# Six-layer stack: expert feed-forward, attention, routed expert attention and selective scan

A Trainium2 kernel in raw Bass, and a series of changes to it. Each change is traced through the code, then its result is given.

The kernel runs six layers over eight sequences, with one program each for the scalar, tensor, pool and vector engines, joined only by semaphores and by `layer_end` after every layer. In each layer, on the tensor and vector engines at least, `overlapped` or `overlapped3` runs `main` for batch b while pieces of the generator `front` for batch b + 1 are fed to it, mostly by `step` at listed slots. In the scan layer the tensor engine spreads B and C rows into PSUM, the scalar engine copies B into `Bs` and makes `dA`, the pool engine makes `dB`, and the vector engine runs the recurrence and multiplies by C. The tensor engine then sums the products over sixteen states. Counts are compared through `seen`, and the rings of four (`dA`, `dB`, `hs`, `hc`, `Bs`) are reused only behind waits on the reader's count.

## The inputs

The reference program's inputs, by name, type and shape:

~~~text
L0_attn_x: float32 [8, 512, 128]
L0_attn_wavelengths: float32 [128]
L0_attn_phase_bias: float32 [128]
L0_attn_Wq: float32 [128, 128]
L0_attn_bq: float32 [128]
L0_attn_Wk: float32 [128, 128]
L0_attn_bk: float32 [128]
L0_attn_Wv: float32 [128, 128]
L0_attn_bv: float32 [128]
L0_attn_Wo: float32 [128, 128]
L0_attn_bo: float32 [128]
L0_ffn_gate_w: float32 [8, 128]
L0_ffn_expert_w: float32 [8, 128, 128]
L1_attn_W_in: float32 [128, 512]
L1_attn_K_conv: float32 [4, 1, 256]
L1_attn_b_conv: float32 [256]
L1_attn_W_x: float32 [128, 96]
L1_attn_W_dt: float32 [64, 256]
L1_attn_b_dt: float32 [256]
L1_attn_A_log: float32 [256, 16]
L1_attn_D: float32 [256]
L1_attn_W_out: float32 [256, 128]
L1_attn_b_out: float32 [128]
L1_ffn_sim_matrix: float32 [128, 16]
L1_ffn_gates: float32 [16]
L1_ffn_q_proj: float32 [16, 128, 64]
L1_ffn_k_proj: float32 [16, 128, 64]
L1_ffn_v_proj: float32 [16, 128, 64]
L1_ffn_o_proj: float32 [16, 64, 128]
~~~

## The kernel

This version passes the check below. Parts that the changes do not touch are left out, as marked.

~~~python
from contextlib import ExitStack
import math
import numpy as np
import concourse.bass as bass
from concourse import mybir
F32 = mybir.dt.float32
BF16 = mybir.dt.bfloat16
ALU = mybir.AluOpType
ACT = mybir.ActivationFunctionType
AX = mybir.AxisListType.X
P = 128
NB = 8
L = 512
NT = L // P
E1 = 8
E2 = 16
HD = 64
NS = 16
DI = 256
NH = DI // P
DR = 64
W3 = 96
EPS = 1e-5
TINY = 1e-24
LOW = -3.0e38
ROUND = 1.5 * 2.0 ** 23
TURN = float(np.nextafter(np.float32(2 * math.pi), np.float32(0)))
HEAD = 64
LEAD = 3
RING = 4
LINKS_FFN, LINKS_ATT, LINKS_MIX, LINKS_SCAN = 26, 12, 40, 22
def seen(count):
    return count + HEAD
PAIRS = E2 // 2
def experts_at(r, b):
    base = 2 * NB * E1 + r * NB * (E2 + PAIRS)
    return base if isinstance(b, int) and b == 0 else b * (E2 + PAIRS) + (base - PAIRS)
def pairs_at(r, b):
    after = experts_at(r, b + 1) + E2
    return after - E2 if isinstance(b, int) and b == NB - 1 else after
def step(steps, slot, at):
    if slot in at:
        next(steps, None)
def finish(steps):
    for _ in steps:
        pass
def overlapped(eng, front, main, chain=None, links=0):
    finish(front(0, 0))
    with eng.Fori(0, NB // 2 - 1) as i:
        if chain:
            chain.enter(i, 2 * links)
        for par in range(2):
            main(2 * i + par, par, front(2 * i + (par + 1), 1 - par))
        if chain:
            chain.leave(NB // 2 - 1, 2 * links)
    main(NB - 2, 0, front(NB - 1, 1))
    main(NB - 1, 1, iter(()))
def overlapped3(eng, front, experts, back, chain=None, links=0):
# ... lines 59 to 71 left out
    def __init__(self, eng, sem):
        self.eng, self.sem, self.before, self.inside, self.done = eng, sem, 0, 0, 0
    def link(self, instruction):
        instruction.then_inc(self.sem, 1)
        self.done += 1
        self.eng.wait_ge(self.sem, self.before + self.inside + self.done)
    def enter(self, i, links):
        self.before, self.done = self.before + self.done, 0
        self.inside = i * links
    def leave(self, times, links):
        assert self.done == links, (self.done, links)
        self.before, self.inside, self.done = self.before + times * links, 0, 0
def macaron(nc, x, wl, phase, WqT, bq, WkT, bk, Wv, bv, WoT, bo, gateT, expT, W_in, K_conv, b_conv, W_x,
            W_dt, b_dt, A_log, D, W_out, b_out, sim, gates, wqkv, wo2, out):
    with ExitStack() as ctx:
        def sb(name, shape, dt=F32):
            return ctx.enter_context(nc.sbuf_tensor(name, shape, dt))
        progress = []
        def sem(name):
            s = ctx.enter_context(nc.semaphore(name))
            progress.append(s)
            return s
        def plain(name):
            return ctx.enter_context(nc.semaphore(name))
# ... lines 96 to 120 left out
        win_sb = sb("win_sb", [P, 2 * DI])
        wx_sb = sb("wx_sb", [P, DR + 2 * NS])
        wdt_sb = sb("wdt_sb", [DR, DI])
        wout_sb = sb("wout_sb", [P, NH, P])
        kc = sb("kc", [P, NH, 4])
# ... lines 126 to 128 left out
        A = sb("A", [P, NH, NS])
# ... lines 130 to 142 left out
        wT3 = [sb(f"wT3{i}", [W3, L], BF16) for i in range(2)]
        xe = [sb(f"xe{i}", [P, L]) for i in range(RING)]
        both = sb("both", [P, 16, L])
        trn = [both[:, i, :] for i in range(2)]
# ... lines 147 to 149 left out
        PT = both[:, 12:16, :]
        vext = sb("vext", [P, NT, P + 2])
        rden = sb("rden", [P, NT])
        qk_sb = sb("qk_sb", [P, NT, P])
        v2 = sb("v2", [P, NT, 2, HD])
        qT = sb("qT", [HD, L])
        kT = sb("kT", [HD, L])
        smax = sb("smax", [P, NT])
        nmax = sb("nmax", [P, NT])
        dens = sb("dens", [P, NT])
        prob = [sb(f"prob{i}", [P, L]) for i in range(2)]
        prT = [sb(f"prT{i}", [P, L]) for i in range(2)]
        at2 = sb("at2", [P, L])
        upad = sb("upad", [P, NH, L + 4])
        cv = sb("cv", [P, NH, L])
        th = sb("th", [P, NH, L])
        u2 = [sb(f"u2{i}", [P, NH, L]) for i in range(2)]
        thr = sb("thr", [P, NH, L])
        g2 = [sb(f"g2{i}", [P, NH, L]) for i in range(2)]
        dlt = sb("dlt", [DR, L])
        az = sb("az", [P, NH, L])
        ez = sb("ez", [P, NH, L])
        lz = sb("lz", [P, NH, L])
        dt_ = [sb(f"dt{i}", [P, NH, L]) for i in range(2)]
        du = [sb(f"du{i}", [P, NH, L]) for i in range(2)]
        bc_f = sb("bc_f", [P, NT, 32])
        bc_r = sb("bc_r", [P, NT, 32])
        bc3 = sb("bc3", [P, NT, W3], BF16)
        bcT3 = [sb(f"bcT3{i}", [W3, L], BF16) for i in range(2)]
        Bs = prob + prT
        dA = [both[:, i, :] for i in range(RING)]
        dB = [both[:, RING + i, :] for i in range(RING)]
        hs = [sb(f"hs{i}", [P, L]) for i in range(RING)]
        hc = [both[:, 2 * RING + i, :] for i in range(RING)]
        yt = both[:, 12:14, :]
        yg = both[:, 14:16, :]
        xb = xe[0]
        bank = [ctx.enter_context(nc.psum_tensor(f"bank{i}", [P, L], F32)) for i in range(8)]
        x_in = plain("x_in")
        w_in = plain("w_in")
        set_pool, set_dve, set_pe, set_act = (plain(n) for n in ("set_pool", "set_dve", "set_pe", "set_act"))
        chain_dve = plain("chain_dve")
        chain_pool = plain("chain_pool")
        layer_done = plain("layer_done")
        stored = plain("stored")
        ln_var = sem("ln_var")
        ln_rstd = sem("ln_rstd")
        xn_made = sem("xn_made")
        xT_ps = sem("xT_ps")
        xT_sb = sem("xT_sb")
        nsq_made = sem("nsq_made")
        invn_made = sem("invn_made")
        lg_ps = sem("lg_ps")
        w3_made = sem("w3_made")
        wT_ps = sem("wT_ps")
        wT_sb = sem("wT_sb")
        bc_ps = sem("bc_ps")
        xe_made = sem("xe_made")
        xe_used = sem("xe_used")
# ... lines 209 to 214 left out
        qkv_sb, qkT_ps, qkT_sb, sc_ps, nmax_made, prob_made, pT_ps, pT_sb, at_ps, at_sb = (
            sem(n) for n in ("qkv_sb", "qkT_ps", "qkT_sb", "sc_ps", "nmax_made", "prob_made", "pT_ps", "pT_sb", "at_ps", "at_sb"))
        pj_ps, pj_used, u_sb, conv_made, th_made, thr_made, gates_made, ln_made, delta_made, bc_rows_ps, bc3_made, \
            bcT_ps, bcT_sb, B_ps, B_sb, C_ps, dA_made, dB_made, h_made, hc_made, hc_used, yg_made, cv_free, dlt_sb, ez_used = (
                sem(n) for n in ("pj_ps", "pj_used", "u_sb", "conv_made", "th_made", "thr_made", "gates_made",
                                 "ln_made", "delta_made", "bc_rows_ps", "bc3_made", "bcT_ps", "bcT_sb", "B_ps", "B_sb",
                                 "C_ps", "dA_made", "dB_made", "h_made", "hc_made", "hc_used", "yg_made", "cv_free",
                                 "dlt_sb", "ez_used"))
        loads = [
# ... lines 224 to 236 left out
        LOADED = 16 * len(loads)
        xr = x.rearrange("b (j p) c -> b p j c", p=P)
        outr = out.rearrange("b (j p) c -> b p j c", p=P)
        def tile(b, j):
            return xs[:, bass.ds(b * L + j * P, P)]
        def seq(b):
            return xs[:, bass.ds(b * L, L)]
        def layer_end(eng, k):
            eng.drain().then_inc(layer_done, 1)
            eng.wait_ge(layer_done, 4 * (k + 1))
# ... lines 247 to 262 left out
        def _(pool):
            chain = Chain(pool, chain_pool)
            chain.link(pool.memset(ident[:], 0.0))
            pool.affine_select(out=ident[:], in_=ident[:], compare_op=ALU.not_equal, fill=1.0, base=0,
                               pattern=[[-1, P]], channel_multiplier=1).then_inc(set_pool, 1)
            pool.memset(ones[:], 1.0).then_inc(set_pool, 1)
            pool.memset(half_neg[:], -0.5).then_inc(set_pool, 1)
            chain.link(pool.memset(causal[:], 0.0))
            pool.affine_select(out=causal[:], in_=causal[:], compare_op=ALU.is_ge, fill=LOW, base=0,
                               pattern=[[-1, P]], channel_multiplier=1).then_inc(set_pool, 1)
            chain.link(pool.memset(pick32[:], 0.0))
            for part in range(3):
                chain.link(pool.affine_select(out=pick32[:], in_=pick32[:], compare_op=ALU.not_equal, fill=1.0,
                                              base=-32 * part, pattern=[[-1, 32]], channel_multiplier=1))
            pool.iota(rev[:], pattern=[[0, NT], [-1, E2]], base=E2, channel_multiplier=0,
                      allow_small_or_imprecise_dtypes=True).then_inc(set_pool, 1)
            for m in (upad[:, :, 0:1], upad[:, :, L + 1:L + 4], w3[:], bc3[:]):
                chain.link(pool.memset(m, 0.0))
            pool.memset(vext[:, :, P:P + 2], 1.0).then_inc(set_pool, 1)
            pool.wait_ge(set_dve, 3)
            pool.wait_ge(set_pool, 6)
            pool.tensor_tensor(simn[:], simq[:], half_neg[:], ALU.pow).then_inc(set_pool, 1)
            layer_end(pool, 0)
            def rstd_of(g):
                pool.wait_ge(ln_var, seen(g + 1))
                pool.tensor_tensor(rstd[:], ve[:], half_neg[:, 0:NT], ALU.pow).then_inc(ln_rstd, 1)
            def invn_of(n):
                pool.wait_ge(nsq_made, seen(n + 1))
                pool.tensor_tensor(invn[:], nsq[:], half_neg[:, 0:NT], ALU.pow).then_inc(invn_made, 1)
            def norms(layer):
                with pool.Fori(0, NB) as b:
                    rstd_of(layer * NB + b)
                    if layer in (3, 5):
                        invn_of((layer // 4) * NB + b)
            def scan(layer):
                def front(b, par):
                    rstd_of(layer * NB + b)
                    yield
                def main(b, par, ahead):
                    pool.wait_ge(gates_made, seen(NH * (b + 1)))
                    for s in range(NS):
                        pool.wait_ge(B_sb, seen(b * NS + s + 1))
                        for h in range(NH):
                            k = NH * s + h
                            pool.wait_ge(h_made, seen(b * NS * NH + k + 1 - RING))
                            pool.tensor_tensor(dB[k % RING], du[par][:, h, :], Bs[s % RING][:], ALU.mult).then_inc(dB_made, 1)
                        step(ahead, s, (0,))
                overlapped(pool, front, main)
            for layer in range(6):
                if layer == 4:
                    scan(layer)
                else:
                    norms(layer)
                layer_end(pool, layer + 1)
        @block.scalar
        def _(act):
            act.wait_ge(w_in, LOADED)
            act.activation(sig[:], sig[:], ACT.Exp, scale=-1.0).then_inc(set_act, 1)
            act.activation(A[:], A[:], ACT.Exp).then_inc(set_act, 1)
            act.wait_ge(set_pe, 1)
            act.activation(wvo[:], bank[0][:, 0:P], ACT.Copy).then_inc(set_act, 1)
            layer_end(act, 0)
            def xT_copy(g, par, reader=None, count=None):
                act.wait_ge(xT_ps, seen(g + 1))
                if reader is not None:
                    act.wait_ge(reader, seen(count))
                act.activation(xnT[par][:], bank[0][:], ACT.Copy).then_inc(xT_sb, 1)
            def wT_copy(n, par, spreads):
                act.wait_ge(wT_ps, seen(n + 1))
                act.wait_ge(bc_ps, seen(spreads))
                act.activation(wT3[par][:], bank[1][0:W3, 0:L // 2].bitcast(BF16), ACT.Copy).then_inc(wT_sb, 1)
            def ffn(layer, r):
                with act.Fori(0, NB // 2) as i:
                    for par in range(2):
                        b = 2 * i + par
                        n = r * NB + b
                        xT_copy(layer * NB + b, par, xe_made, (n - 1) * E1)
                        act.wait_ge(ex_in, seen(n + 1))
                        act.activation(ex[:, :, 0], m2[:], ACT.Exp).then_inc(ex_out, 1)
                        wT_copy(n, par, (n - 1) * E1)
            def attention(layer):
                def front(b, par):
                    xT_copy(layer * NB + b, par, v_ps, b - 1)
                    yield
                    act.wait_ge(s_ps, seen(NT * b))
                    for k in range(4):
                        act.wait_ge(frac_made, seen(4 * b + k + 1))
                        act.activation(feat[:, k, :], frac[:, k, :], ACT.Sin, scale=TURN).then_inc(feat_made, 1)
                    yield
                def main(b, par, ahead):
                    act.wait_ge(acc_ps, seen(b))
                    for k in range(NT):
                        act.wait_ge(s_ps, seen(NT * b + k + 1))
                        act.activation(PT[:, k, :], bank[2 + k % 2][:], ACT.Exp, scale=1.0 / math.sqrt(P)).then_inc(p_made, 1)
                        step(ahead, k, (0,))
                    finish(ahead)
                overlapped(act, front, main)
            def routed(layer, r):
# ... lines 361 to 371 left out
                def back(b, par):
                    n = r * NB + b
                    act.wait_ge(qkT_ps, seen(n + 1))
                    act.activation(qT[:], bank[0][0:HD, :], ACT.Copy).then_inc(qkT_sb, 1)
                    act.activation(kT[:], bank[0][HD:P, :], ACT.Copy).then_inc(qkT_sb, 1)
                    for t in range(NT):
                        w = (t + 1) * P
                        act.wait_ge(nmax_made, seen(NT * n + t + 1))
                        act.wait_ge(pT_ps, seen(NT * n + t - 1))
                        act.activation(prob[t % 2][:, 0:w], bank[6][:, 0:w], ACT.Exp, bias=nmax[:, t:t + 1],
                                       scale=HD ** -0.5, accum_out=dens[:, t:t + 1]).then_inc(prob_made, 1)
                        act.wait_ge(pT_ps, seen(NT * n + t + 1))
                        act.wait_ge(at_ps, seen(NT * n + t - 1))
                        act.activation(prT[t % 2][:, 0:w], bank[0][:, 0:w], ACT.Copy).then_inc(pT_sb, 1)
                    act.wait_ge(at_ps, seen(NT * (n + 1)))
                    act.activation(at2[:], bank[7][:], ACT.Copy).then_inc(at_sb, 1)
                    yield
                def experts(b, par, behind, ahead):
                    finish(behind)
                    next(ahead, None)
                    act.wait_ge(xe_used, seen(experts_at(r, b) + E2))
                    for h in range(2):
                        qkv = bank[4 + h][:, 0:2 * 3 * HD].rearrange("p (j c) -> p j c", j=2)
                        act.activation(qk_sb[:, 2 * h:2 * h + 2, :], qkv[:, :, 0:P], ACT.Copy).then_inc(qkv_sb, 1)
                        for d in range(2):
                            act.activation(v2[:, 2 * h:2 * h + 2, d, :], qkv[:, :, P:3 * HD], ACT.Copy).then_inc(qkv_sb, 1)
                    finish(ahead)
                overlapped3(act, front, experts, back)
            def scan(layer):
                def front(b, par):
                    xT_copy(layer * NB + b, par, pj_ps, 7 * (b - 2) + 5)
                    yield
                    U = 7 * b
                    for h in range(NH):
                        act.wait_ge(pj_ps, seen(U + h + 1))
                        act.wait_ge(conv_made, seen(NH * b - 1 + h))
                        act.activation(upad[:, h, 1:L + 1], bank[7][:], ACT.Copy).then_inc(pj_used, 1)
                        yield
                    act.wait_ge(gates_made, seen(NH * b))
                    for h in range(NH):
                        act.wait_ge(pj_ps, seen(U + 2 + h + 1))
                        act.activation(thr[:, h, :], bank[7][:], ACT.Tanh, scale=0.5).then_inc(thr_made, 1)
                        yield
                    for h in range(NH):
                        act.wait_ge(conv_made, seen(NH * b + h + 1))
                        act.activation(th[:, h, :], cv[:, h, :], ACT.Tanh, scale=0.5).then_inc(th_made, 1)
                        if h == 0:
                            yield
                            act.wait_ge(pj_ps, seen(U + 5))
                            act.activation(dlt[:], bank[7][0:DR, :], ACT.Copy).then_inc(pj_used, 1)
                        yield
                    act.wait_ge(bcT_ps, seen(b + 1))
                    act.activation(bcT3[par][:], bank[1][0:W3, 0:L // 2].bitcast(BF16), ACT.Copy).then_inc(bcT_sb, 1)
                    yield
                    for h in range(NH):
                        act.wait_ge(pj_ps, seen(U + 5 + h + 1))
                        act.activation(az[:, h, :], bank[7][:], ACT.Abs, bias=bdt[:, h:h + 1]).then_inc(ez_used, 1)
                        act.wait_ge(ez_used, seen(4 * b + 2 * h + 1))
                        act.activation(ez[:, h, :], az[:, h, :], ACT.Exp, scale=-1.0).then_inc(ez_used, 1)
                        yield
                    act.wait_ge(ez_used, seen(4 * b + 4))
                    for h in range(NH):
                        act.activation(lz[:, h, :], ez[:, h, :], ACT.Ln, bias=1.0).then_inc(ln_made, 1)
                    yield
                def main(b, par, ahead):
                    def copy_B(s):
                        act.wait_ge(B_ps, seen(b * NS + s + 1))
                        act.wait_ge(dB_made, seen(NH * (b * NS + s + 1 - RING)))
                        act.activation(Bs[s % RING][:], bank[2][:], ACT.Copy).then_inc(B_sb, 1)
                    def exps(s):
                        for h in range(NH):
                            k = NH * s + h
                            act.wait_ge(h_made, seen(b * NS * NH + k + 1 - RING))
                            act.activation(dA[k % RING], dt_[par][:, h, :], ACT.Exp, scale=A[:, h, s:s + 1]).then_inc(dA_made, 1)
                    for s in range(LEAD):
                        copy_B(s)
                    act.wait_ge(gates_made, seen(NH * (b + 1)))
                    exps(0)
                    for s in range(NS):
                        if s + 1 < NS:
                            exps(s + 1)
                        if s + LEAD < NS:
                            copy_B(s + LEAD)
                        step(ahead, s, (2, 3, 4, 5, 7, 8, 9, 10, 11, 12, 13, 14))
                    finish(ahead)
                overlapped(act, front, main)
            for layer, work in enumerate((lambda: ffn(0, 0), lambda: attention(1), lambda: ffn(2, 1),
                                          lambda: routed(3, 0), lambda: scan(4), lambda: routed(5, 1))):
                work()
                layer_end(act, layer + 1)
        @block.tensor
        def _(pe):
            pe.wait_ge(w_in, LOADED)
            pe.matmul(bank[0][:, 0:P], wv_sb[:], wo_sb[:], start=True, stop=True).then_inc(set_pe, 1)
            pe.wait_ge(set_dve, 2)
            pe.matmul(bank[1][:, 0:P], bv_wide[:], wo_sb[:], start=True, stop=True).then_inc(set_pe, 1)
            pe.wait_ge(set_pool, 2)
            pe.matmul(bank[2][:, 0:E2], ones[:], simq[:], start=True, stop=True).then_inc(set_pe, 1)
            layer_end(pe, 0)
            def xT(g):
                pe.wait_ge(xT_sb, seen(g))
                for j in range(NT):
                    pe.wait_ge(xn_made, seen(NT * g + j + 1))
                    m = pe.transpose(bank[0][:, j * P:(j + 1) * P], xn[:, j, :], ident[:])
                m.then_inc(xT_ps, 1)
            def logits(g, n, par, w, e):
                pe.wait_ge(xT_sb, seen(g + 1))
                pe.wait_ge(wT_sb, seen(n))
                for j in range(NT):
                    m = pe.matmul(bank[1][:, j * e:(j + 1) * e], xnT[par][:, j * P:(j + 1) * P], w[:, 0:e], start=True, stop=True)
                m.then_inc(lg_ps, 1)
            def transpose3(parts, ready, count, done):
                pe.wait_ge(ready, count)
# ... lines 485 to 488 left out
            def experts(first, count, spread3, weight, banks, width, selector, beside):
                def bc(e):
                    pe.wait_ge(xe_made, seen(first + e - 1))
                    pe.matmul(bank[2 + e % 2][:], selector(e), spread3[:], start=True, stop=True).then_inc(bc_ps, 1)
                per = NT // len(banks)
                bc(0)
                for e in range(count):
# ... lines 496 to 498 left out
                    for j in range(NT):
                        m = pe.matmul(banks[j // per][:, (j % per) * width:(j % per + 1) * width],
                                      xe[e % RING][:, j * P:(j + 1) * P], weight[:, e, :],
                                      start=(e == 0 and j % per == 0), stop=(e == count - 1 and j % per == per - 1))
                    m.then_inc(xe_used, 1)
# ... lines 504 to 511 left out
            def ffn(layer, r):
                def front(b, par):
                    return routing(layer * NB + b, r * NB + b, par, gate_sb, E1)
                def main(b, par, ahead):
                    n = r * NB + b
                    pe.wait_ge(wT_sb, seen(n + 1))
                    pe.wait_ge(acc_used, seen(layer * NB + b - 1))
                    experts(n * E1, E1, wT3[par], exp_sb, [bank[7 - par]], P, lambda e: pick[:, e, :],
                            lambda e: step(ahead, e, (2, 4)))
                    finish(ahead)
                overlapped(pe, front, main)
            def attention(layer):
                def front(b, par):
                    g = layer * NB + b
                    xT(g)
                    yield
                    pe.wait_ge(xT_sb, seen(g + 1))
                    for k, w in enumerate((wq_sb, wk_sb)):
                        pe.wait_ge(turn_used, seen(2 * b - 1 + k))
                        pe.matmul(bank[4 + k][:], w[:], xnT[par][:], start=True, stop=True).then_inc(qk_ps, 1)
                    yield
                    pe.wait_ge(v_made, seen(b))
                    for j in range(NT):
                        m = pe.matmul(bank[6][:, j * P:(j + 1) * P], xnT[par][:, j * P:(j + 1) * P], wvo[:], start=True, stop=True)
                    m.then_inc(v_ps, 1)
                    yield
                def main(b, par, ahead):
                    for k in range(NT):
                        pe.wait_ge(feat_made, seen(4 * b + 4))
                        pe.wait_ge(p_made, seen(NT * b + k - 1))
                        for c in range(2):
                            m = pe.matmul(bank[2 + k % 2][:], feat[:, 2 + c, k * P:(k + 1) * P], feat[:, c, :],
                                          start=(c == 0), stop=(c == 1))
                        m.then_inc(s_ps, 1)
                        step(ahead, k, (0, 1))
                    pe.wait_ge(acc_used, seen(layer * NB + b))
                    pe.wait_ge(v_made, seen(b + 1))
                    for k in range(NT):
                        pe.wait_ge(p_made, seen(NT * b + k + 1))
                        for j in range(NT):
                            m = pe.matmul(bank[(7, 1)[j // 2]][:, (j % 2) * (P + 2):(j % 2 + 1) * (P + 2)],
                                          PT[:, k, j * P:(j + 1) * P], vext[:, k, :],
                                          start=(k == 0 and j % 2 == 0), stop=(k == NT - 1 and j % 2 == 1))
                    m.then_inc(acc_ps, 1)
                    finish(ahead)
                overlapped(pe, front, main)
            def routed(layer, r):
# ... lines 559 to 563 left out
                def back(b, par):
# ... lines 565 to 584 left out
                    for t in range(NT):
                        pe.wait_ge(prob_made, seen(NT * n + t + 1))
                        pe.wait_ge(pT_sb, seen(NT * n + t))
                        for k in range(t + 1):
                            m = pe.transpose(bank[0][:, k * P:(k + 1) * P], prob[t % 2][:, k * P:(k + 1) * P], ident[:])
                        m.then_inc(pT_ps, 1)
                        if t + 1 < NT:
# ... lines 592 to 596 left out
                        for k in range(t + 1):
                            m = pe.matmul(bank[7][:, t * P:(t + 1) * P], v2[:, k, :, :].rearrange("p a c -> p (a c)"),
                                          prT[t % 2][:, k * P:(k + 1) * P], start=(k == 0), stop=(k == t))
                        m.then_inc(at_ps, 1)
                        yield
# ... lines 602 to 605 left out
                def middle(b, par, behind, ahead):
                    pe.wait_ge(wT_sb, seen(2 * NB + r * NB + b + 1))
                    pe.wait_ge(qkv_sb, seen(6 * (r * NB + b)))
                    def beside(e):
                        step(behind, e, range(0, 13))
                        step(ahead, e, (13, 15))
                    experts(experts_at(r, b), E2, wT3[par], wqkv_sb, [bank[4], bank[5]], 3 * HD, lambda e: pick[:, e, :], beside)
                    if not (isinstance(b, int) and b == 0):
                        pairs(b - 1, 1 - par, lambda e: step(ahead, e, (6,)))
                    finish(ahead)
                def last(b, par):
# ... lines 617 to 619 left out
                overlapped3(pe, front, middle, last)
            def scan(layer):
                def front(b, par):
                    g = layer * NB + b
                    U = 7 * b
                    xT(g)
                    yield
                    pe.wait_ge(xT_sb, seen(g + 1))
                    pe.wait_ge(bcT_sb, seen(b))
                    for j in range(NT):
                        m = pe.matmul(bank[1][:, j * 32:(j + 1) * 32], xnT[par][:, j * P:(j + 1) * P], wx_sb[:, DR:DR + 32], start=True, stop=True)
                    m.then_inc(bc_rows_ps, 1)
                    pe.wait_ge(acc_used, seen(g - 1))
                    for k in range(2 * NH):
                        if k:
                            pe.wait_ge(pj_used, seen(U + k))
                        pe.matmul(bank[7][:], win_sb[:, k * P:(k + 1) * P], xnT[par][:], start=True, stop=True).then_inc(pj_ps, 1)
                        yield
                    pe.wait_ge(pj_used, seen(U + 4))
                    pe.matmul(bank[7][0:DR, :], wx_sb[:, 0:DR], xnT[par][:], start=True, stop=True).then_inc(pj_ps, 1)
                    yield
                    transpose3(bc3, bc3_made, seen(b + 1), bcT_ps)
                    yield
                    for h in range(NH):
                        pe.wait_ge(pj_used, seen(U + 5 + h))
                        pe.matmul(bank[7][:], wdt_sb[:, h * P:(h + 1) * P], dlt[:], start=True, stop=True).then_inc(pj_ps, 1)
                        yield
                def main(b, par, ahead):
                    pe.wait_ge(bcT_sb, seen(b + 1))
                    def spread_B(s):
                        pe.wait_ge(B_sb, seen(b * NS + s))
                        pe.matmul(bank[2][:], pick[:, s, :], bcT3[par][:], start=True, stop=True).then_inc(B_ps, 1)
                    def spread_C(s):
                        pe.wait_ge(hc_made, seen(NH * (b * NS + s - 1)))
                        pe.matmul(bank[(3, 6)[s % 2]][:], pick[:, NS + s, :], bcT3[par][:], start=True, stop=True).then_inc(C_ps, 1)
                    for s in range(LEAD):
                        spread_B(s)
                    spread_C(0)
                    for s in range(NS):
                        if s + LEAD < NS:
                            spread_B(s + LEAD)
                        if s + 1 < NS:
                            spread_C(s + 1)
                        for h in range(NH):
                            k = NH * s + h
                            pe.wait_ge(hc_made, seen(b * NS * NH + k + 1))
                            if s == 0:
                                pe.wait_ge(yg_made, seen(NH * b))
                            pe.matmul(bank[4 + h][:], ident[:], hc[k % RING], start=(s == 0), stop=(s == NS - 1)).then_inc(hc_used, 1)
                        step(ahead, s, (1, 2, 3, 4, 6, 8, 9, 10, 12))
                    finish(ahead)
                    pe.wait_ge(pj_used, seen(7 * (b + 1) if isinstance(b, int) and b == NB - 1 else 7 * (b + 2)))
                    pe.wait_ge(yg_made, seen(NH * (b + 1)))
                    for j in range(NT):
                        for h in range(NH):
                            m = pe.matmul(bank[7][:, j * P:(j + 1) * P], yg[:, h, j * P:(j + 1) * P], wout_sb[:, h, :],
                                          start=(h == 0), stop=(h == NH - 1))
                    m.then_inc(acc_ps, 1)
                overlapped(pe, front, main)
            for layer, work in enumerate((lambda: ffn(0, 0), lambda: attention(1), lambda: ffn(2, 1),
                                          lambda: routed(3, 0), lambda: scan(4), lambda: routed(5, 1))):
                work()
                layer_end(pe, layer + 1)
        @block.vector
        def _(dve):
            chain = Chain(dve, chain_dve)
            link = chain.link
            def over(v, e):
                return v.unsqueeze(2).to_broadcast([P, NT, e])
            dve.wait_ge(w_in, LOADED)
            dve.tensor_tensor(simq[:], sim_sb[:], sim_sb[:], ALU.mult).then_inc(set_dve, 1)
            dve.tensor_copy(bv_wide[:], cols[:, 4:5].to_broadcast([P, P])).then_inc(set_dve, 1)
# ... lines 692 to 747 left out
            def scale_tiles(first, count, what, beside):
                for e in range(count):
                    dve.wait_ge(bc_ps, seen(first + e + 1))
                    dve.wait_ge(xe_used, seen(first + e + 1 - RING))
                    dve.tensor_tensor(xe[e % RING][:], what, bank[2 + e % 2][:], ALU.mult).then_inc(xe_made, 1)
                    beside(e)
            def ffn(layer, r):
                def front(b, par):
                    n = r * NB + b
                    yield from norm(layer * NB + b, b)
                    dve.wait_ge(lg_ps, seen(n + 1))
                    link(dve.tensor_copy(lg[:, :, 0:E1], bank[1][:, 0:NT * E1].rearrange("p (j e) -> p j e", e=E1)))
                    top_two(E1)
                    dve.tensor_tensor(m2[:], m2[:], m1[:], ALU.subtract).then_inc(ex_in, 1)
                    yield
                    dve.wait_ge(ex_out, seen(n + 1))
                    link(dve.tensor_scalar(den[:], ex[:, :, 0], 1.0, None, ALU.add))
                    link(dve.reciprocal(den[:], den[:]))
                    link(dve.tensor_tensor(m2[:], ex[:, :, 0], den[:], ALU.mult))
                    link(dve.tensor_tensor(wts[:, :, 0:E1], oh1[:, :, 0:E1], over(den[:], E1), ALU.mult))
                    link(dve.tensor_tensor(oh2[:, :, 0:E1], oh2[:, :, 0:E1], over(m2[:], E1), ALU.mult))
                    link(dve.tensor_tensor(wts[:, :, 0:E1], wts[:, :, 0:E1], oh2[:, :, 0:E1], ALU.add))
                    dve.wait_ge(wT_ps, seen(n))
                    three_parts(wts[:, :, 0:E1], rem[:, :, 0:E1], w3, E1, w3_made)
                    yield
                def main(b, par, ahead):
                    n = r * NB + b
                    dve.wait_ge(xT_sb, seen(layer * NB + b + 1))
                    scale_tiles(n * E1, E1, xnT[par][:], lambda e: step(ahead, e, (0, 1, 5, 6)))
                    finish(ahead)
                    dve.wait_ge(xe_used, seen((n + 1) * E1))
                    dve.scalar_tensor_tensor(seq(b), bank[7 - par][:], 0.5, seq(b), ALU.mult, ALU.add).then_inc(acc_used, 1)
                overlapped(dve, front, main, chain, LINKS_FFN)
            def attention(layer):
                def front(b, par):
                    yield from norm(layer * NB + b, b)
                    for k in range(2):
                        dve.wait_ge(qk_ps, seen(2 * b + k + 1))
                        dve.wait_ge(frac_made, seen(4 * b + 2 * k))
                        dve.tensor_scalar(trn[0], bank[4 + k][:], turn[:, 0:1], turn[:, 1 + k:2 + k], ALU.mult, ALU.add).then_inc(turn_used, 1)
                        dve.wait_ge(turn_used, seen(2 * b + k + 1))
                        link(dve.tensor_scalar(trn[1], trn[0], 0.25, None, ALU.add))
                        for c in range(2):
                            link(dve.tensor_scalar(whole[c], trn[1 - c], ROUND, -ROUND, ALU.add, ALU.add))
                            dve.wait_ge(feat_made, seen(4 * b - 3 + 2 * k + c))
                            dve.tensor_tensor(frac[:, 2 * k + c, :], trn[1 - c], whole[c], ALU.subtract).then_inc(frac_made, 1)
                    yield
                    dve.wait_ge(v_ps, seen(b + 1))
                    dve.wait_ge(acc_ps, seen(b))
                    dve.tensor_tensor(vext[:, :, 0:P], bank[6][:].rearrange("p (j c) -> p j c", j=NT),
                                      brow[:].unsqueeze(1).to_broadcast([P, NT, P]), ALU.add).then_inc(v_made, 1)
                    yield
                def main(b, par, ahead):
                    for _ in range(3):
                        next(ahead, None)
                    dve.wait_ge(acc_ps, seen(b + 1))
                    for h in range(2):
                        pv = bank[(7, 1)[h]][:, 0:2 * (P + 2)].rearrange("p (j c) -> p j c", j=2)
                        link(dve.reciprocal(rden[:, 2 * h:2 * h + 2], pv[:, :, P]))
                    for j in range(NT):
                        o = (j % 2) * (P + 2)
                        m = dve.scalar_tensor_tensor(tile(b, j), bank[(7, 1)[j // 2]][:, o:o + P], rden[:, j:j + 1], tile(b, j), ALU.mult, ALU.add)
                    m.then_inc(acc_used, 1)
                    finish(ahead)
                overlapped(dve, front, main, chain, LINKS_ATT)
            def routed(layer, r):
# ... lines 814 to 861 left out
                def middle(b, par, behind, ahead):
                    def beside(e):
                        step(behind, e, (2, 4, 6, 8))
                        step(ahead, e, (10, 11))
                    dve.wait_ge(xT_sb, seen(layer * NB + b + 1))
                    scale_tiles(experts_at(r, b), E2, xnT[par][:], beside)
                    next(ahead, None)
                    if not (isinstance(b, int) and b == 0):
                        pairs(b - 1, lambda e: step(ahead, e, (2,)))
                    finish(ahead)
                overlapped3(dve, front, middle, back, chain, LINKS_MIX)
            def scan(layer):
                def front(b, par):
                    U = 7 * b
# ... lines 876 to 881 left out
                    for h in range(NH):
                        dve.wait_ge(pj_used, seen(U + h + 1))
                        link(dve.tensor_scalar(cv[:, h, :], upad[:, h, 0:L], kc[:, h, 0:1], bcv[:, h:h + 1], ALU.mult, ALU.add))
                        for k in range(1, 4):
# ... lines 886 to 890 left out
                    for h in range(NH):
                        dve.wait_ge(thr_made, seen(NH * b + h + 1))
                        dve.scalar_tensor_tensor(g2[par][:, h, :], thr[:, h, :], 1.0, bank[7][:], ALU.add, ALU.mult).then_inc(pj_used, 1)
                        yield
                    for h in range(NH):
# ... lines 896 to 898 left out
                    for h in range(NH):
                        dve.wait_ge(ez_used, seen(4 * b + 2 * h + 1))
                        dve.tensor_scalar(dt_[par][:, h, :], bank[7][:], bdt[:, h:h + 1], 0.0, ALU.add, ALU.max).then_inc(pj_used, 1)
                        yield
                    for h in range(NH):
                        dve.wait_ge(pj_used, seen(U + 6 + h))
                        dve.wait_ge(ln_made, seen(NH * b + h + 1))
                        link(dve.tensor_tensor(dt_[par][:, h, :], dt_[par][:, h, :], lz[:, h, :], ALU.add))
                        dve.scalar_tensor_tensor(du[par][:, h, :], dt_[par][:, h, :], 0.5, u2[par][:, h, :], ALU.mult, ALU.mult).then_inc(gates_made, 1)
                        yield
                def main(b, par, ahead):
                    K = b * NS * NH
                    def times_C(k):
                        dve.wait_ge(h_made, seen(K + k + 1))
                        dve.wait_ge(C_ps, seen(b * NS + k // NH + 1))
                        dve.wait_ge(hc_used, seen(K + k + 1 - RING))
                        dve.tensor_tensor(hc[k % RING], hs[k % RING][:], bank[(3, 6)[(k // NH) % 2]][:], ALU.mult).then_inc(hc_made, 1)
                    for k in range(NS * NH):
                        dve.wait_ge(dA_made, seen(K + k + 1))
                        dve.wait_ge(dB_made, seen(K + k + 1))
                        dve.wait_ge(hc_made, seen(K + k + 1 - RING))
                        dve.tensor_tensor_scan(hs[k % RING][:], dA[k % RING], dB[k % RING], 0.0, ALU.mult, ALU.add).then_inc(h_made, 1)
                        if k:
                            times_C(k - 1)
                        step(ahead, k, (0, 2, 7, 8, 10, 12, 15, 18, 22, 26, 29, 30, 31))
                    times_C(NS * NH - 1)
                    dve.wait_ge(hc_used, seen(K + NS * NH))
                    for h in range(NH):
                        link(dve.scalar_tensor_tensor(yt[:, h, :], u2[par][:, h, :], dhalf[:, h:h + 1], bank[4 + h][:], ALU.mult, ALU.add))
                    for h in range(NH):
                        dve.scalar_tensor_tensor(yg[:, h, :], yt[:, h, :], 0.5, g2[par][:, h, :], ALU.mult, ALU.mult).then_inc(yg_made, 1)
                    finish(ahead)
                    dve.wait_ge(acc_ps, seen(NB + b + 1))
                    link(dve.tensor_tensor(xb[:].rearrange("p (j c) -> p j c", j=NT), bank[7][:].rearrange("p (j c) -> p j c", j=NT),
                                           bout_row[:].unsqueeze(1).to_broadcast([P, NT, P]), ALU.add))
                    dve.tensor_tensor(seq(b), seq(b), xb[:], ALU.add).then_inc(acc_used, 1)
# ... lines 935 to 939 left out
def kernel(**inputs):
# ... lines 941 to 959 left out
    for name, v in laid.items():
        v = _np.ascontiguousarray(v)
        arrays[f"in_{name}_dram"] = v
        args.append(nc.dram_tensor(f"in_{name}_dram", v.shape, _mybir.dt.from_np(v.dtype), kind="ExternalInput").ap())
    args.append(nc.dram_tensor("out_0_dram", (8, 512, 128), _mybir.dt.float32, kind="ExternalOutput").ap())
# ... lines 965 to 968 left out
~~~

## The check

Each version is built for the chip and then run in the instruction-level simulator with its race detector on. The run must end, and the outputs must be finite and agree with the reference within bounds. A version can fail by a data race (a PSUM bank conflict among them), a semaphore race, a deadlock, NaN or inf, wrong values, a read of memory that it has not written, or a refusal by the build. The simulator fills memory that was never written with NaN and refuses most reads of bytes that still belong to an earlier tile.

## Change 1, to the kernel above

~~~diff
--- before.py
+++ after.py
@@ -434,25 +434,16 @@
                         act.activation(lz[:, h, :], ez[:, h, :], ACT.Ln, bias=1.0).then_inc(ln_made, 1)
                     yield
                 def main(b, par, ahead):
-                    def copy_B(s):
+                    act.wait_ge(gates_made, seen(NH * (b + 1)))
+                    for s in range(NS):
                         act.wait_ge(B_ps, seen(b * NS + s + 1))
-                        act.wait_ge(dB_made, seen(NH * (b * NS + s + 1 - RING)))
-                        act.activation(Bs[s % RING][:], bank[2][:], ACT.Copy).then_inc(B_sb, 1)
-                    def exps(s):
+                        act.wait_ge(dB_made, seen(NH * (b * NS + s - 1)))
+                        act.activation(Bs[s % 2][:], bank[2][:], ACT.Copy).then_inc(B_sb, 1)
                         for h in range(NH):
                             k = NH * s + h
                             act.wait_ge(h_made, seen(b * NS * NH + k + 1 - RING))
                             act.activation(dA[k % RING], dt_[par][:, h, :], ACT.Exp, scale=A[:, h, s:s + 1]).then_inc(dA_made, 1)
-                    for s in range(LEAD):
-                        copy_B(s)
-                    act.wait_ge(gates_made, seen(NH * (b + 1)))
-                    exps(0)
-                    for s in range(NS):
-                        if s + 1 < NS:
-                            exps(s + 1)
-                        if s + LEAD < NS:
-                            copy_B(s + LEAD)
-                        step(ahead, s, (2, 3, 4, 5, 7, 8, 9, 10, 11, 12, 13, 14))
+                        step(ahead, s, range(3, NS))
                     finish(ahead)
                 overlapped(act, front, main)
             for layer, work in enumerate((lambda: ffn(0, 0), lambda: attention(1), lambda: ffn(2, 1),
~~~

The scalar engine's scan `main` now copies B and computes `dA` one state at a time, writes `Bs[s % 2]`, and steps `ahead` at `range(3, NS)`. Two things are to be checked: whether the tensor engine's `LEAD`-ahead `spread_B` and its `front` slots never wait in a cycle with the new order, and whether each `Bs` slot the pool engine reads is the one written for that state.

At state 6 the tensor engine issues `spread_B(9)` first, which waits for `B_sb` to count the copy of state 8. The scalar engine makes that copy behind its slot 7. With `range(3, NS)`, slot 7 is the second `thr`, waiting for `pj_ps` at U + 4. The tensor engine issues that product in slot 6, behind `spread_B(9)`. This circle closes, so the first place fails.

The scalar engine writes state 2's row into `Bs[0]`, while the pool engine still reads `Bs[s % RING]`, which is `Bs[2]`, that is `prT[0]`. Its earlier writer is layer 3, through `prT[t % 2][:, 0:w]`: t = 0 and t = 2 write 128 and 384 columns. Columns 384 to 511 were never written. The pool engine's waits at state 2, `B_sb` at 3 and `h_made` at 1 and 2, are met, so it reads them.

This comes before the circle: the scalar engine's state 7 waits for `dB_made` at 12, which covers pool states 0 to 5. The product at state 2 reads unwritten memory.

Verdict: it reads memory that it has not written, or goes out of bounds.

Result: the version read memory that it had not written, or went out of bounds.

~~~text
RuntimeError: Attempt to read data for sbuf tensor prT0 (id: 85) accessed memory that's partially uninitialized
~~~

## Change 2, to the kernel above

~~~diff
--- before.py
+++ after.py
@@ -26,7 +26,6 @@
 ROUND = 1.5 * 2.0 ** 23
 TURN = float(np.nextafter(np.float32(2 * math.pi), np.float32(0)))
 HEAD = 64
-LEAD = 3
 RING = 4
 LINKS_FFN, LINKS_ATT, LINKS_MIX, LINKS_SCAN = 26, 12, 40, 22
 def seen(count):
@@ -176,7 +175,7 @@
         bc_r = sb("bc_r", [P, NT, 32])
         bc3 = sb("bc3", [P, NT, W3], BF16)
         bcT3 = [sb(f"bcT3{i}", [W3, L], BF16) for i in range(2)]
-        Bs = prob + prT
+        Bs = [sb(f"Bs{i}", [P, L]) for i in range(2)]
         dA = [both[:, i, :] for i in range(RING)]
         dB = [both[:, RING + i, :] for i in range(RING)]
         hs = [sb(f"hs{i}", [P, L]) for i in range(RING)]
@@ -305,7 +304,7 @@
                         for h in range(NH):
                             k = NH * s + h
                             pool.wait_ge(h_made, seen(b * NS * NH + k + 1 - RING))
-                            pool.tensor_tensor(dB[k % RING], du[par][:, h, :], Bs[s % RING][:], ALU.mult).then_inc(dB_made, 1)
+                            pool.tensor_tensor(dB[k % RING], du[par][:, h, :], Bs[s % 2][:], ALU.mult).then_inc(dB_made, 1)
                         step(ahead, s, (0,))
                 overlapped(pool, front, main)
             for layer in range(6):
@@ -434,24 +433,15 @@
                         act.activation(lz[:, h, :], ez[:, h, :], ACT.Ln, bias=1.0).then_inc(ln_made, 1)
                     yield
                 def main(b, par, ahead):
-                    def copy_B(s):
+                    act.wait_ge(gates_made, seen(NH * (b + 1)))
+                    for s in range(NS):
                         act.wait_ge(B_ps, seen(b * NS + s + 1))
-                        act.wait_ge(dB_made, seen(NH * (b * NS + s + 1 - RING)))
-                        act.activation(Bs[s % RING][:], bank[2][:], ACT.Copy).then_inc(B_sb, 1)
-                    def exps(s):
+                        act.wait_ge(dB_made, seen(NH * (b * NS + s - 1)))
+                        act.activation(Bs[s % 2][:], bank[2][:], ACT.Copy).then_inc(B_sb, 1)
                         for h in range(NH):
                             k = NH * s + h
                             act.wait_ge(h_made, seen(b * NS * NH + k + 1 - RING))
                             act.activation(dA[k % RING], dt_[par][:, h, :], ACT.Exp, scale=A[:, h, s:s + 1]).then_inc(dA_made, 1)
-                    for s in range(LEAD):
-                        copy_B(s)
-                    act.wait_ge(gates_made, seen(NH * (b + 1)))
-                    exps(0)
-                    for s in range(NS):
-                        if s + 1 < NS:
-                            exps(s + 1)
-                        if s + LEAD < NS:
-                            copy_B(s + LEAD)
                         step(ahead, s, (2, 3, 4, 5, 7, 8, 9, 10, 11, 12, 13, 14))
                     finish(ahead)
                 overlapped(act, front, main)
@@ -646,20 +636,15 @@
                         yield
                 def main(b, par, ahead):
                     pe.wait_ge(bcT_sb, seen(b + 1))
-                    def spread_B(s):
+                    def spread(s):
                         pe.wait_ge(B_sb, seen(b * NS + s))
                         pe.matmul(bank[2][:], pick[:, s, :], bcT3[par][:], start=True, stop=True).then_inc(B_ps, 1)
-                    def spread_C(s):
                         pe.wait_ge(hc_made, seen(NH * (b * NS + s - 1)))
                         pe.matmul(bank[(3, 6)[s % 2]][:], pick[:, NS + s, :], bcT3[par][:], start=True, stop=True).then_inc(C_ps, 1)
-                    for s in range(LEAD):
-                        spread_B(s)
-                    spread_C(0)
+                    spread(0)
                     for s in range(NS):
-                        if s + LEAD < NS:
-                            spread_B(s + LEAD)
                         if s + 1 < NS:
-                            spread_C(s + 1)
+                            spread(s + 1)
                         for h in range(NH):
                             k = NH * s + h
                             pe.wait_ge(hc_made, seen(b * NS * NH + k + 1))
~~~

`Bs` becomes two buffers of its own, and the scan spreads B and C together one state ahead instead of B by `LEAD`. Two things are to be checked: whether the scalar engine's `dB_made` wait covers the pool engine's last read of `Bs[s % 2]` before it is overwritten, and whether the unchanged `step` slots leave no cycle of waits with the shorter lead.

Before writing `Bs[s % 2]` the scalar engine waits for `dB_made` at `NH * (b * NS + s - 1)`. The pool engine raises it twice per state, so the count covers every state through s - 2, the last reader of that slot. At s = 0 and s = 1 it covers states 14 and 15 of the batch before. The overwrite is ordered.

The tensor engine reaches slot s behind state s's `hc` matmuls. They need `times_C(2s + 1)`, issued after scan 2s + 2, whose `dA` the scalar engine makes after its own slot s. Each scalar slot must therefore draw on a lower tensor slot: `xnT` 2 on 1, `upad` 3 and 4 on 2 and 3, `thr` 5 and 7 on 4 and 6, `dlt` 9 on 8, `bcT3` 11 on 9, `az` 12 and 13 on 10 and 12. All do.

In return, tensor slots 2, 3, 4 and 10 wait for scalar slots 2, 3, 4 and 9, already passed. Slots 6, 8 and 12 wait for the vector engine's `g2` and `dt_` results, which rest on `thr` and `az` and so on tensor slots 4, 6 and 10. `spread(s + 1)` waits for state s's copy, made before scalar slot s. No circle closes.

Verdict: it passes the check.

Result: the version passed the check.

## Change 3, to the kernel above

~~~diff
--- before.py
+++ after.py
@@ -305,7 +305,7 @@
                         for h in range(NH):
                             k = NH * s + h
                             pool.wait_ge(h_made, seen(b * NS * NH + k + 1 - RING))
-                            pool.tensor_tensor(dB[k % RING], du[par][:, h, :], Bs[s % RING][:], ALU.mult).then_inc(dB_made, 1)
+                            pool.tensor_tensor(dB[k % RING], du[par][:, h, :], Bs[s % 2][:], ALU.mult).then_inc(dB_made, 1)
                         step(ahead, s, (0,))
                 overlapped(pool, front, main)
             for layer in range(6):
~~~

The pool engine's `dB` product in the scan now indexes `Bs` by `s % 2` instead of `s % RING`. Two things are to be checked: whether the scalar engine's `dB_made` wait in `copy_B` keeps the slot the pool engine reads from being overwritten during that read, and whether that slot holds the B row that `copy_B` wrote for the same state.

`copy_B(4)` writes `Bs[0]`, which is `prob[0]`, after waiting for `dB_made` at NH * (4 + 1 - 4) = 2, the two products of state 0. Under `s % RING` state 0 was that slot's last reader. Now the pool engine reads `Bs[0]` at state 2 as well, with k = 4 and k = 5.

The waits around `copy_B(4)` reach little further. `exps(2)` asks for scans k = 0 and 1. `spread_B(4)` stands behind state 0's `hc` matmuls, which need `times_C(1)`, issued after scan k = 2, which waits for three products. Only k = 0, 1 and 2 are covered. The scalar engine may overwrite `prob[0]` while the product of k = 5 still reads it, so the first place breaks with a data race.

For state 2, `copy_B(2)` fills `Bs[2]`, but the pool engine reads `Bs[0]`, filled for state 0. States with s % 4 of 2 or 3 get a wrong row, eight of sixteen. That fault shows only when outputs are compared, whereas the race is met at `copy_B(4)` in the first batch.

Verdict: it fails with a data race.

Result: the version failed with a data race.

~~~text
RaceCondition: Single-core race (core 0)
WRITE(prob0) without proper synchronization with prior op READ(prob0) which is Pool instruction #70, but this WRITE is only synchronized with Pool instructions through #67.
Prior Instruction I-319 :  PL TensorTensor wait:S[h_made]>=R[Pool_tmp_316] out=[dt.float32@both_set+2560:[[8192, 128], [1, 512]]] in=[dt.float32@du0_set+512:[[1024, 128], [1, 512]], dt.float32@prob0_set:[[512, 128], [1, 512]]] op=AluOpType.mult  update:S[dB_made]++1
Current Instruction I-1449 : ACT Activation wait:S[dB_made]>=R[Activation_tmp_1446] out=[dt.float32@prob0_set:[[512, 128], [1, 512]]] in=[dt.float32@bank2_set:[[512, 128], [1, 512]], 0, 1, 0] func=ActivationFunctionType.Copy  update:S[B_sb]++1
~~~
